# A change to a kernel

A Trainium2 kernel in Tile for eight cores. Each change is traced through the code before it is run; then its result is given, and at the end why.

## The inputs

From the reference program:

~~~python
kernel_name = 'mk_recurrent_d1_jaxref_r8_d548a4'
~~~

The reference program's inputs, by name, type and shape, before any split over the cores:

~~~text
L0_attn_X: bfloat16 [4, 1024, 128]
L0_attn_Wq: bfloat16 [128, 1024]
L0_attn_Wk: bfloat16 [128, 1024]
L0_attn_Wv: bfloat16 [128, 1024]
L0_attn_Wpost: bfloat16 [1024, 128]
L0_ffn_weight: bfloat16 [128, 128]
L0_ffn_bias: bfloat16 [128]
~~~

## The kernel

This version passes the check below.

~~~python
from concourse import mybir
import concourse.bass as bass
from concourse.masks import make_identity
from concourse.libnrt import PhysicalAddress, TRN2_NUM_CORES_PER_NODE as NODE
from concourse.kernels.custom_comms.mesh import tile_mesh_allgather_device
from concourse.kernels.custom_comms.operand import DstId, remote_transfer
from concourse.kernels.custom_comms.subchip_allgather import get_dma_mask_from_physical, logical_to_physical_core_id
F32 = mybir.dt.float32
BF = mybir.dt.bfloat16
F16 = mybir.dt.float16
I32 = mybir.dt.int32
AF = mybir.ActivationFunctionType
ALU = mybir.AluOpType
AX = mybir.AxisListType
ET = mybir.EngineType
SHIFT = 64.0
RMAX = 1e30
RMIN = 1e-33
NB = 8
NCH = 8 * NB
def input_shard_spec():
    return {"L0_attn_X": (("core_a", "core_b"), "hbm", None)}
def kernel(tc, ins, outs):
    nc = tc.nc
    out = outs[0]
    X = ins["L0_attn_X"]
    with (
        tc.sbuf_pool(name="c", bufs=1) as cp,
        tc.sbuf_pool(name="pp", bufs=12) as pp,
        tc.sbuf_pool(name="wk", bufs=2) as wp,
        tc.psum_pool(name="s", bufs=3) as sp,
        tc.psum_pool(name="a", bufs=1) as ap_,
        tc.manual_schedule(engines={ET.PE, ET.Activation, ET.DVE, ET.Pool, ET.SP}),
    ):
        x = cp.tile([128, 4, 128], BF, name="x")
        for h in range(2):
            nc.sync.dma_start(out=x[:, 2 * h : 2 * h + 2, :], in_=X[0, :, :].rearrange("(p t) d -> p t d", t=4)[:, 2 * h : 2 * h + 2, :])
        Wk = cp.tile([128, 1024], BF, name="Wk")
        Wq = cp.tile([128, 1024], BF, name="Wq")
        Wv = cp.tile([128, 1024], BF, name="Wv")
        Wp = cp.tile([128, NB, 128], BF, name="Wp")
        Wf = cp.tile([128, 128], BF, name="Wf")
        bz = cp.tile([128, 128], BF, name="bz")
        oh = cp.tile([128, 128], BF, name="oh")
        nc.scalar.dma_start(out=Wk[:, 0:256], in_=ins["L0_attn_Wk"][:, 0:256])
        nc.sync.dma_start(out=Wq[:, 0:256], in_=ins["L0_attn_Wq"][:, 0:256])
        nc.scalar.dma_start(out=Wv[:, 0:256], in_=ins["L0_attn_Wv"][:, 0:256])
        nc.sync.dma_start(out=Wk[:, 256:1024], in_=ins["L0_attn_Wk"][:, 256:1024])
        nc.sync.dma_start(out=Wq[:, 256:1024], in_=ins["L0_attn_Wq"][:, 256:1024])
        nc.sync.dma_start(out=Wv[:, 256:1024], in_=ins["L0_attn_Wv"][:, 256:1024])
        nc.sync.dma_start(out=Wf[:], in_=ins["L0_ffn_weight"][:, :])
        nc.sync.dma_start(out=Wp[:], in_=ins["L0_attn_Wpost"][:, :].rearrange("(k p) o -> p k o", p=128))
        rank = nc.sync.partition_id()
        warm = cp.tile([128, 512], BF, name="warm")
        nc.vector.memset(warm[:], 0.0)
        eps = cp.tile([128, 1], F32, name="eps")
        nc.vector.memset(eps[:], 1e-5)
        jk = cp.tile([128, 1], F32, name="jk")
        idt = cp.tile([128, 128], F16, name="idt")
        make_identity(nc, idt[:])
        V = [cp.tile([128, 4, 4, 66], F16, name=f"V{g}") for g in range(4)]
        Vo = [cp.tile([128, 4, 4, 66], F16, name=f"Vo{g}") for g in range(4)]
        K_ = [cp.tile([128, 512], F16, name=f"K{p}") for p in range(NB)]
        Q_ = [cp.tile([128, 512], F16, name=f"Q{p}") for p in range(NB)]
        Ko = [cp.tile([128, 512], F16, name=f"Ko{p}") for p in range(NB)]
        for g in range(4):
            nc.gpsimd.memset(V[g][:, :, :, 64:66], 1.0)
        wm = [ap_.tile([128, 2, 512], F32, name="A")]
        def dummy(n, w=512):
            for _ in range(n):
                nc.tensor.matmul(wm[0][:, 0, 0:w], lhsT=warm[:, 0:128], rhs=warm[:, 0:w], start=True, stop=True)
        dummy(8)
        shared = [t[:] for t in Ko] + [t[:] for t in Vo]
        cc_cm = tc.collective(replica_groups=[list(range(8))], shared_outs=shared, sems=9)
        cc = cc_cm.__enter__()
        SEM = {("K", 0): 0, ("V", 0): 1, ("K", 1): 2, ("K", 2): 3, ("V", 1): 3, ("K", 3): 4, ("K", 4): 5, ("V", 2): 5,
               ("K", 5): 6, ("K", 6): 7, ("V", 3): 7, ("K", 7): 8}
        sent = {}
        def exchange(key, src, dst):
            k = SEM[key]
            for arm in tc.SwitchCoreId([ET.Pool], n=NODE):
                pa = PhysicalAddress(arm.pa.node_id, arm.pa.rid, arm.pa.pnc ^ 1)
                cc.remote_dma_fused([remote_transfer(
                    dst_ids=[DstId(rid=pa.rid, pnc=pa.pnc)],
                    dma_engine_mask=get_dma_mask_from_physical(arm.pa.phys, pa.phys),
                    remote_sem=cc.sems[k].sem, src=src, dst=dst)])
            sent.setdefault(k, []).append(dst)
            if len(sent[k]) == list(SEM.values()).count(k):
                cc.wait_inc(cc.sems[k], 16 * len(sent[k]), acquire=sent[k])
        st = cp.tile([128, 4, 6], F32, name="st")
        mv = cp.tile([128, 4, 2], F32, name="mv")
        rs = cp.tile([128, 4], F32, name="rs")
        mr = cp.tile([128, 1], F32, name="mr")
        xn = cp.tile([128, 4, 128], F16, name="xn")
        xnT = cp.tile([128, 512], F16, name="xnT")
        bn = lambda t: nc.vector.bn_stats(out=st[:, t, :], in_=x[:, t, :])
        ag = lambda t: nc.vector.bn_aggr(out=mv[:, t, :], in_=st[:, t, :])
        sq = lambda h: nc.scalar.activation(rs[:, 2 * h : 2 * h + 2], mv[:, 2 * h : 2 * h + 2, 1], AF.Sqrt, bias=eps[:])
        rc = lambda h: nc.vector.reciprocal(rs[:, 2 * h : 2 * h + 2], rs[:, 2 * h : 2 * h + 2])
        ap = lambda t: nc.vector.tensor_scalar(out=xn[:, t, :], in0=x[:, t, :], scalar1=mv[:, t, 0:1], scalar2=rs[:, t : t + 1],
                                               op0=ALU.subtract, op1=ALU.mult)
        bn(0), bn(1), ag(0), ag(1), sq(0), bn(2), bn(3), ag(2), rc(0), ag(3), sq(1)
        nc.gpsimd.tensor_scalar(out=mr[:], in0=mv[:, 3:4, 0], scalar1=-1.0, scalar2=1.0, op0=ALU.mult, op1=ALU.mult)
        nc.scalar.activation(jk[:], eps[:], AF.Exp)
        ap(0), ap(1), rc(1), ap(2)
        nc.gpsimd.tensor_scalar(out=xn[:, 3, :], in0=x[:, 3, :], scalar1=mr[:], scalar2=rs[:, 3:4], op0=ALU.add, op1=ALU.mult)
        T0 = [sp.tile([128, 2, 128], F16, name="S") for _ in range(2)]
        for t in range(4):
            nc.tensor.transpose(T0[t // 2][:, t % 2, :], xn[:, t, :], idt[:])
        for h in range(2):
            nc.vector.tensor_copy(out=xnT[:, 256 * h : 256 * h + 256], in_=T0[h][:].rearrange("p t d -> p (t d)"))
        AT = cp.tile([128, NB, 512], F16, name="AT")
        R = cp.tile([128, NB, 2, 4], F32, name="R")
        st_ = {}
        def projKQ(p):
            wk, wq = Wk[:, p * 128 : p * 128 + 128], Wq[:, p * 128 : p * 128 + 128]
            S = sp.tile([128, 2, 512], F32, name="S")
            nc.tensor.matmul(S[:, 1, :], lhsT=wq, rhs=xnT[:], start=True, stop=True)
            nc.tensor.matmul(S[:, 0, :], lhsT=wk, rhs=xnT[:], start=True, stop=True)
            nc.vector.tensor_copy(out=Q_[p][:], in_=S[:, 1, :])
            nc.vector.tensor_copy(out=K_[p][:], in_=S[:, 0, :])
            exchange(("K", p), K_[p][:], Ko[p][:])
        def first_scores():
            wk, wq = Wk[:, 0:128], Wq[:, 0:128]
            SQ = sp.tile([128, 2, 512], F32, name="S")
            SK = ap_.tile([128, 2, 512], F32, name="A")
            S2 = sp.tile([128, 2, 512], F32, name="S")
            K, Q = K_[0], Q_[0]
            lo, hi = slice(0, 256), slice(256, 512)
            nc.tensor.matmul(SQ[:, 0, lo], lhsT=wq, rhs=xnT[:, lo], start=True, stop=True)
            nc.tensor.matmul(SK[:, 0, lo], lhsT=wk, rhs=xnT[:, lo], start=True, stop=True)
            nc.scalar.copy(Q[:, lo], SQ[:, 0, lo])
            nc.vector.tensor_copy(out=K[:, 0:128], in_=SK[:, 0, 0:128])
            nc.vector.tensor_copy(out=K[:, 128:256], in_=SK[:, 0, 128:256])
            nc.tensor.matmul(S2[:, 0, lo], lhsT=wq, rhs=xnT[:, hi], start=True, stop=True)
            nc.tensor.matmul(S2[:, 1, lo], lhsT=wk, rhs=xnT[:, hi], start=True, stop=True)
            nc.vector.tensor_copy(out=Q[:, hi], in_=S2[:, 0, lo])
            nc.vector.tensor_copy(out=K[:, hi], in_=S2[:, 1, lo])
            exchange(("K", 0), K[:], Ko[0][:])
            Sb = sp.tile([128, 2, 512], F32, name="S")
            Ph = []
            for kt in range(2):
                S = sp.tile([128, 2, 512], F32, name="S")
                for h in range(2):
                    hs = slice(64 * h, 64 * h + 64)
                    nc.tensor.matmul(S[:, h, lo], lhsT=K[hs, kt * 128 : kt * 128 + 128], rhs=Q[hs, lo], start=True, stop=True)
                P = cp.tile([128, 2, 256], BF, name=f"Ph{kt}")
                nc.scalar.activation(P[:], S[:, :, lo], AF.Exp, bias=-SHIFT, scale=0.125)
                Ph.append(P)
            for kt in range(2):
                for h in range(2):
                    hs = slice(64 * h, 64 * h + 64)
                    nc.tensor.matmul(Sb[:, h, kt * 256 : kt * 256 + 256], lhsT=K[hs, kt * 128 : kt * 128 + 128], rhs=Q[hs, hi], start=True, stop=True)
            Pb = pp.tile([128, 2, 512], BF, name="P")
            nc.scalar.activation(Pb[:], Sb[:], AF.Exp, bias=-SHIFT, scale=0.125)
            for kt in range(2):
                st_[kt] = [[Ph[kt][:, h, 0:128], Ph[kt][:, h, 128:256], Pb[:, h, kt * 256 : kt * 256 + 128], Pb[:, h, kt * 256 + 128 : kt * 256 + 256]]
                           for h in range(2)]
            wm[0] = ap_.tile([128, 2, 512], F32, name="A")
        def projV(S, g, half):
            for i in range(2):
                kt = 2 * half + i
                nc.tensor.matmul(S[:, i * 256 : i * 256 + 256], lhsT=xnT[:, kt * 128 : kt * 128 + 128],
                                 rhs=Wv[:, g * 256 : g * 256 + 256], start=True, stop=True)
        def evacV(S, g, half):
            Sv = S.rearrange("p (k h e) -> p k h e", k=2, e=64)
            nc.vector.tensor_copy(out=V[g][:, 2 * half : 2 * half + 2, :, 0:64], in_=Sv)
            if half == 1:
                exchange(("V", g), V[g][:], Vo[g][:])
        def scores(i):
            p, kt = divmod(i, 8)
            S = sp.tile([128, 1024], F32, name="S")
            for h in range(2):
                hs = slice(64 * h, 64 * h + 64)
                ks = slice((kt % 4) * 128, (kt % 4) * 128 + 128)
                K = (K_ if kt < 4 else Ko)[p][hs, ks]
                nc.tensor.matmul(S[:, h * 512 : h * 512 + 512], lhsT=K, rhs=Q_[p][hs, :], start=True, stop=True)
            P = pp.tile([128, 1024], BF, name="P")
            nc.scalar.activation(P[:], S[:], AF.Exp, bias=-SHIFT, scale=0.125)
            st_[i] = [[P[:, h * 512 + q * 128 : h * 512 + q * 128 + 128] for q in range(4)] for h in range(2)]
        def av(i):
            p, kt = divmod(i, 8)
            if kt == 0:
                st_[("A", p)] = ap_.tile([128, 2, 512], F32, name="A")
            A = st_[("A", p)]
            P = st_.pop(i)
            Vt = (V if kt < 4 else Vo)[p // 2]
            for h in range(2):
                for q in range(4):
                    nc.tensor.matmul(A[:, h, q * 65 : q * 65 + 65], lhsT=P[h][q],
                                     rhs=Vt[:, kt % 4, (2 * p + h) % 4, 0:65], start=(kt == 0 and q == 0),
                                     stop=kt == 7, skip_group_check=True)
            if kt == 7 and p < NB - 1:
                norm(p)
        def norm(p):
            A = st_.pop(("A", p))
            An = wp.tile([128, 4, 128], F16, name="An")
            Av = A[:, :, 0:260].rearrange("p h (q e) -> p h q e", e=65)
            nc.vector.reciprocal(R[:, p], Av[:, :, :, 64])
            nc.vector.tensor_tensor(out=An[:].rearrange("p q (h e) -> p h q e", h=2), in0=Av[:, :, :, 0:64],
                                    in1=R[:, p].unsqueeze(3).to_broadcast([128, 2, 4, 64]), op=ALU.mult)
            st_[("An", p)] = An
        def trans(T, p):
            An = st_.pop(("An", p))
            for t in range(4):
                nc.tensor.transpose(T[:, t * 128 : t * 128 + 128], An[:, t, :], idt[:])
        xf = cp.tile([128, 4, 128], F32, name="xf")
        nm = cp.tile([128, 4], F32, name="nm")
        g2 = cp.tile([128, 512], F32, name="g2")
        th = cp.tile([128, 512], F32, name="th")
        xp = cp.tile([128, 4, 128], BF, name="xp")
        xd = cp.tile([128, 4, 128], F16, name="xd")
        wd = cp.tile([128, 128], F16, name="wd")
        xdT = cp.tile([128, 5, 128], F16, name="xdT")
        ones = cp.tile([128, 128], BF, name="ones")
        fls = cp.tile([128, 8, 2], F32, name="fls")
        PIECES = ((0, 0, 64, 0, 0), (0, 64, 128, 1, 0), (1, 0, 64, 2, 0), (1, 64, 96, 3, 0), (1, 96, 128, 3, 64))
        every = [cp.tile([128, 8, 256], BF, name=f"every{c}") for c in range(4)]
        def rows(piece):
            tp, lo, hi, c, P0 = piece
            return slice(P0, P0 + 2 * (hi - lo))
        def cols(t, piece):
            tp, lo, hi, c, P0 = piece
            return t.rearrange("e (t q) -> e t q", t=4)[:, 2 * tp : 2 * tp + 2, lo:hi]
        xnP = cp.tile([128, 512], F16, name="xnP")
        xdP = cp.tile([128, 512], F16, name="xdP")
        def permute(dst, src):
            for piece in PIECES:
                c, r = piece[3], rows(piece)
                nc.gpsimd.tensor_copy(out=dst[:, c * 128 + r.start : c * 128 + r.stop].rearrange("e (t q) -> e t q", t=2), in_=cols(src, piece))
        def halves(piece):
            tp, lo, hi, c, P0 = piece
            n = hi - lo
            return [(half, slice(P0 + half * n, P0 + half * n + n)) for half in range(2)]
        def load_xp():
            xv = X[0, :, :].rearrange("(p t) d -> p t d", t=4)
            for piece in PIECES:
                tp, lo, hi, c, P0 = piece
                for half, r in halves(piece):
                    nc.sync.dma_start(out=xp[r, c, :], in_=xv[lo:hi, 2 * tp + half, :])
        def ffn_x():
            nc.gpsimd.tensor_scalar(out=nm[:], in0=mv[:, :, 0], scalar1=-1.0, scalar2=1.0, op0=ALU.mult, op1=ALU.mult)
            for t in range(4):
                nc.gpsimd.tensor_scalar(out=xf[:, t, :], in0=x[:, t, :], scalar1=nm[:, t : t + 1],
                                        scalar2=rs[:, t : t + 1], op0=ALU.add, op1=ALU.mult)
            nc.gpsimd.memset(ones[:], 1.0)
            nc.gpsimd.memset(bz[:], 0.0)
            nc.gpsimd.memset(oh[:], 0.0)
            nc.gpsimd.memset(oh[0:1, :], 1.0)
            nc.sync.dma_start(out=bz[0:1, :], in_=ins["L0_ffn_bias"][None, :])
        def clear():
            load_xp()
            permute(xnP, xnT[:])
            for e in every:
                nc.gpsimd.memset(e[:], 0.0)
        def quant(src, nb, dst, tag):
            mx = cp.tile([128, nb], F32, name="mx" + tag)
            sc = cp.tile([128, nb], F32, name="sc" + tag)
            rc = cp.tile([128, nb], F32, name="rc" + tag)
            y = cp.tile([128, nb, 32], F32, name="y" + tag)
            m = cp.tile([128, nb, 32], F32, name="m" + tag)
            z = cp.tile([128, nb, 32], F32, name="z" + tag)
            bc = lambda t: t[:].unsqueeze(2).to_broadcast([128, nb, 32])
            def q0():
                nc.vector.tensor_reduce(out=mx[:], in_=src, axis=AX.X, op=ALU.max, apply_absolute_value=True)
                nc.vector.tensor_scalar(out=sc[:], in0=mx[:], scalar1=1.0 / 7.5, scalar2=1e-30, op0=ALU.mult, op1=ALU.max)
                nc.vector.reciprocal(rc[:], sc[:])
                nc.gpsimd.tensor_tensor(out=y[:], in0=src, in1=bc(rc), op=ALU.mult)
            def q1():
                nc.vector.tensor_scalar(out=m[:].bitcast(I32), in0=y[:].bitcast(I32), scalar1=0x7F800000, scalar2=None,
                                        op0=ALU.bitwise_and)
                nc.vector.tensor_scalar(out=m[:], in0=m[:], scalar1=1.0, scalar2=1.5 * 2.0**20, op0=ALU.max, op1=ALU.mult)
                nc.vector.scalar_tensor_tensor(out=z[:], in0=y[:], scalar=-1e-6, in1=m[:], op0=ALU.add, op1=ALU.add)
                nc.gpsimd.tensor_tensor(out=z[:], in0=z[:], in1=m[:], op=ALU.subtract)
                nc.gpsimd.tensor_tensor(out=dst, in0=z[:], in1=bc(sc), op=ALU.mult)
            return q0, q1
        wq0, wq1 = quant(Wf[:].rearrange("p (b k) -> p b k", k=32), 4, wd[:].rearrange("p (b k) -> p b k", k=32), "w")
        xq0, xq1 = quant(xf[:].rearrange("p t (b k) -> p (t b) k", k=32), 16, xd[:].rearrange("p t (b k) -> p (t b) k", k=32), "x")
        def ffn_t(T):
            for t in range(4):
                nc.tensor.transpose(T[:, t * 128 : t * 128 + 128], xd[:, t, :], idt[:])
            nc.tensor.transpose(T[:, 512:640], wd[:], idt[:])
        def ffn_m():
            H = sp.tile([128, 4, 128], F32, name="S")
            for piece in PIECES:
                c, r = piece[3], rows(piece)
                nc.tensor.matmul(H[r, c, :], lhsT=xdP[:, c * 128 + r.start : c * 128 + r.stop], rhs=xdT[:, 4, :], start=c == 0 or piece[4] > 0, stop=False, skip_group_check=True)
                nc.tensor.matmul(H[r, c, :], lhsT=oh[:, 0 : r.stop - r.start], rhs=bz[:], start=False, stop=True, skip_group_check=True)
            silu2(H)
        def silu2(H):
            Hf = H[:].rearrange("p t d -> p (t d)")
            nc.scalar.activation(th[:], Hf, AF.Tanh, scale=0.5)
            nc.vector.scalar_tensor_tensor(out=g2[:], in0=th[:], scalar=1.0, in1=Hf, op0=ALU.add, op1=ALU.mult)
        first_scores()
        nxt = {"s": 2, "a": 0}
        def do_s():
            scores(nxt["s"])
            nxt["s"] += 1
        def do_a(lag):
            if nxt["a"] < nxt["s"] - lag:
                av(nxt["a"])
                nxt["a"] += 1
        def slotK(b):
            if b + 1 < NB:
                projKQ(b + 1)
            else:
                ffn_m()
        def slotT(b):
            S = sp.tile([128, 1024], F32, name="S")
            T = S[:, 0:256].bitcast(F16)
            if b > 0:
                trans(T, b - 1)
            if b < 6:
                projV(S[:, 512:1024], 1 + b // 2, b % 2)
            elif b == 6:
                FT = S[:, 512:832].bitcast(F16)
                ffn_t(FT)
            if b > 0:
                nc.vector.tensor_copy(out=AT[:, b - 1, :], in_=T)
            if b < 6:
                evacV(S[:, 512:1024], 1 + b // 2, b % 2)
            elif b == 6:
                nc.vector.tensor_copy(out=xdT[:], in_=FT.rearrange("p (t d) -> p t d", t=5))
                permute(xdP, xdT[:, 0:4, :].rearrange("e t q -> e (t q)"))
        extra = {(1, 0): wq0, (1, 3): wq1, (2, 0): xq0, (2, 8): xq1, (3, 4): clear}
        FIRST = "VsDDssKsasasT"
        PAT = "asassaaKsasasssaaT"
        def slotV():
            S = sp.tile([128, 1024], F32, name="S")
            projV(S[:, 0:512], 0, 0)
            projV(S[:, 512:1024], 0, 1)
            evacV(S[:, 0:512], 0, 0)
            evacV(S[:, 512:1024], 0, 1)
            ffn_x()
        for b in range(NB):
            n = 2 if b == 0 else 0
            for ch in FIRST if b == 0 else PAT:
                if ch == "s":
                    do_s()
                    n += 1
                elif ch == "a":
                    do_a(4 if b < NB - 1 else 3)
                elif ch == "K":
                    slotK(b)
                elif ch == "T":
                    slotT(b)
                elif ch == "V":
                    slotV()
                elif ch == "D":
                    dummy(1)
                f = extra.pop((b, n), None)
                if f:
                    f()
        cc_cm.__exit__(None, None, None)
        cc2_cm = tc.collective(replica_groups=[list(range(8))], shared_outs=[e[:] for e in every] + [fls[:]], sems=len(PIECES) + 1, stream="gather")
        cc2 = cc2_cm.__enter__()
        while nxt["a"] < NCH:
            do_a(0)
        wm[0] = sp.tile([128, 2, 512], F32, name="S")
        dummy(4)
        p = NB - 1
        A = st_.pop(("A", p))
        Av = A[:, :, 0:260].rearrange("p h (q e) -> p h q e", e=65)
        nc.vector.reciprocal(R[:, p], Av[:, :, :, 64])
        Ah = [cp.tile([128, 2, 128], F16, name=f"Ah{i}") for i in range(2)]
        for i in range(2):
            qs = slice(2 * i, 2 * i + 2)
            nc.vector.tensor_tensor(out=Ah[i][:].rearrange("p q (h e) -> p h q e", h=2), in0=Av[:, :, qs, 0:64],
                                    in1=R[:, p, :, qs].unsqueeze(3).to_broadcast([128, 2, 2, 64]), op=ALU.mult)
        rm = cp.tile([128, 2], F32, name="rm")
        fb = cp.tile([128, 2], BF, name="fb")
        fl = cp.tile([128, 2], F32, name="fl")
        Rf = R[:].rearrange("p b h q -> p (b h q)")
        nc.vector.tensor_reduce(out=rm[:, 0:1], in_=Rf, axis=AX.X, op=ALU.max)
        nc.vector.tensor_reduce(out=rm[:, 1:2], in_=Rf, axis=AX.X, op=ALU.min)
        for i in range(2):
            T = sp.tile([128, 2, 128], F16, name="S")
            for t in range(2):
                nc.tensor.transpose(T[:, t, :], Ah[i][:, t, :], idt[:])
            nc.vector.tensor_copy(out=AT[:, p, i * 256 : i * 256 + 256], in_=T[:].rearrange("p t q -> p (t q)"))
            if i == 0:
                nc.vector.tensor_single_scalar(out=fb[:, 0:1], in_=rm[:, 0:1], scalar=RMAX, op=ALU.is_gt)
                nc.vector.tensor_single_scalar(out=fb[:, 1:2], in_=rm[:, 1:2], scalar=RMIN, op=ALU.is_lt)
        def flag1():
            F = ap_.tile([128, 2], F32, name="A")
            nc.tensor.matmul(F[:], lhsT=ones[:], rhs=fb[:], start=True, stop=True)
            nc.vector.tensor_copy(out=fl[:], in_=F[:])
            cc2.remote_dma_broadcast_einops(fls[:], fl[:], remote_sem=cc2.sems[len(PIECES)], repeat="R p f -> S p R f")
            cc2.wait_inc(cc2.sems[len(PIECES)], 16, acquire=[fls[:]])
        G = cp.tile([128, NB, 4, 128], F16, name="G")
        res = [cp.tile([128, 128], BF, name=f"res{c}") for c in range(4)]
        def gelu_post(O, piece, groups, mid=None):
            tp, lo, hi, c, P0 = piece
            r = rows(piece)
            nc.tensor.matmul(O[r], lhsT=xnP[:, c * 128 + r.start : c * 128 + r.stop], rhs=idt[:], start=True, stop=False, skip_group_check=True)
            Av = AT[:].rearrange("e b (t q) -> e b t q", t=4)
            for i, (b0, b1) in enumerate(groups):
                nc.scalar.activation(G[:, b0:b1, c, r].rearrange("e b (t q) -> e b t q", t=2), Av[:, b0:b1, 2 * tp : 2 * tp + 2, lo:hi], AF.Gelu)
                if mid and i == 0:
                    mid()
                for p in range(b0, b1):
                    nc.tensor.matmul(O[r], lhsT=G[:, p, c, r], rhs=Wp[:, p, :], start=False, stop=p == NB - 1, skip_group_check=True)
        def finish(O, piece):
            c, r = piece[3], rows(piece)
            tmp = wp.tile([128, 128], F16, name="tmp")
            nc.vector.scalar_tensor_tensor(out=tmp[r], in0=O[r], scalar=0.5, in1=g2[r, c * 128 : c * 128 + 128], op0=ALU.mult, op1=ALU.mult)
            nc.vector.tensor_tensor(out=res[c][r], in0=tmp[r], in1=xp[r, c, :], op=ALU.add)
        cnt = cp.tile([128, 1], F32, name="cnt")
        ci = cp.tile([128, 1], I32, name="ci")
        GROUPS = (((0, 7), (7, 8)), ((0, 8),), ((0, 5), (5, 8)), ((0, 8),), ((0, 6), (6, 8)))
        for j, piece in enumerate(PIECES):
            O = sp.tile([128, 128], F32, name="S")
            gelu_post(O, piece, GROUPS[j], flag1 if j == 0 else None)
            finish(O, piece)
            if j == 1:
                nc.vector.tensor_reduce(out=cnt[:], in_=fls[:].rearrange("p r f -> p (r f)"), axis=AX.X, op=ALU.add)
                nc.vector.tensor_copy(out=ci[:], in_=cnt[:])
        for part in (range(len(PIECES)),):
            for arm in tc.SwitchCoreId([ET.Pool], n=4 * NODE):
                r = arm.logical % 8
                dst = logical_to_physical_core_id((arm.logical - r) % NODE, arm.node_id_4, trn_type="TRN2")
                pa = PhysicalAddress.from_phys(dst)
                mask = get_dma_mask_from_physical(arm.pa.phys, dst)
                bits = [1 << i for i in range(16) if mask >> i & 1]
                masks = [sum(bits[half::2]) for half in range(2)]
                for j in part:
                    tp, lo, hi, c, P0 = PIECES[j]
                    cc2.remote_dma_fused([remote_transfer(
                        dst_ids=[DstId(rid=pa.rid, pnc=pa.pnc)], dma_engine_mask=masks[half], remote_sem=cc2.sems[j].sem,
                        src=res[c][hr], dst=every[c][lo:hi, r, half * 128 : half * 128 + 128])
                        for half, hr in halves(PIECES[j])])
                if r == 0:
                    tot = 0
                    for q in range(8):
                        src = logical_to_physical_core_id((arm.logical + q) % NODE, arm.node_id_4, trn_type="TRN2")
                        tot += bin(get_dma_mask_from_physical(src, dst)).count("1")
                    for j in part:
                        tp, lo, hi, c, P0 = PIECES[j]
                        cc2.wait_inc(cc2.sems[j], tot, acquire=[every[c][lo:hi]])
        cc2_cm.__exit__(None, None, None)
        ov = out[:, :, :].rearrange("b (h p t) d -> p b h (t d)", h=2, t=4)
        def store(j, piece):
            tp, lo, hi = piece[:3]
            nc.sync.dma_start(out=ov[lo:hi, :, :, tp * 256 : tp * 256 + 256],
                              in_=every[piece[3]][lo:hi].rearrange("p (b h) f -> p b h f", h=2))
        with tc.If(rank == 0):
            for j, piece in enumerate(PIECES):
                store(j, piece)
        bad = nc.values_load(ci[0:1, 0:1], min_val=0, max_val=8192)
        with tc.If(bad > 0):
            for p in range(NB):
                An = wp.tile([128, 4, 128], F16, name="An")
                A = ap_.tile([128, 4, 2, 64], F32, name="A")
                sm = wp.tile([128, 4, 2], F32, name="fsm")
                for h in range(2):
                    hs = slice(64 * h, 64 * h + 64)
                    for t0 in (0, 2):
                        mx = wp.tile([128, 2], F32, name="fmx")
                        E = wp.tile([128, 2, 8, 128], F16, name="fE")
                        S2 = []
                        for u in range(2):
                            t = t0 + u
                            S = sp.tile([128, 2, 512], F32, name="S")
                            for i, K in enumerate((K_[p], Ko[p])):
                                nc.tensor.matmul(S[:, i, :], lhsT=Q_[p][hs, t * 128 : t * 128 + 128], rhs=K[hs, :], start=True, stop=True)
                            nc.vector.tensor_reduce(out=mx[:, u : u + 1], in_=S[:].rearrange("p i f -> p (i f)"), axis=AX.X, op=ALU.max)
                            S2.append(S)
                        nc.vector.tensor_scalar(out=mx[:], in0=mx[:], scalar1=-0.125, scalar2=None, op0=ALU.mult)
                        for u in range(2):
                            nc.scalar.activation(E[:, u].rearrange("p k q -> p (k q)"), S2[u][:].rearrange("p i f -> p (i f)"), AF.Exp,
                                                 bias=mx[:, u : u + 1], scale=0.125, accum_out=sm[:, t0 + u, h : h + 1])
                        ET_ = sp.tile([128, 2, 8, 128], F16, name="S")
                        for u in range(2):
                            for kt in range(8):
                                nc.tensor.transpose(ET_[:, u, kt, :], E[:, u, kt, :], idt[:])
                        Es = wp.tile([128, 2, 8, 128], F16, name="fEs")
                        nc.vector.tensor_copy(out=Es[:], in_=ET_[:])
                        for u in range(2):
                            for kt in range(8):
                                nc.tensor.matmul(A[:, t0 + u, h, :], lhsT=Es[:, u, kt, :],
                                                 rhs=(V if kt < 4 else Vo)[p // 2][:, kt % 4, (2 * p + h) % 4, 0:64],
                                                 start=kt == 0 and u == 0 and t0 == 0 and h == 0, stop=kt == 7, skip_group_check=True)
                nc.vector.reciprocal(sm[:], sm[:])
                nc.vector.tensor_tensor(out=An[:].rearrange("p q (h e) -> p q h e", h=2), in0=A[:],
                                        in1=sm[:].unsqueeze(3).to_broadcast([128, 4, 2, 64]), op=ALU.mult)
                T = sp.tile([128, 512], F16, name="S")
                for t in range(4):
                    nc.tensor.transpose(T[:, t * 128 : t * 128 + 128], An[:, t, :], idt[:])
                nc.vector.tensor_copy(out=AT[:, p, :], in_=T[:])
            H = sp.tile([128, 4, 128], F32, name="S")
            for t in range(4):
                nc.tensor.matmul(H[:, t, :], lhsT=xdT[:, t, :], rhs=xdT[:, 4, :], start=t == 0, stop=False, skip_group_check=True)
                nc.tensor.matmul(H[:, t, :], lhsT=oh[:], rhs=bz[:], start=False, stop=True, skip_group_check=True)
            silu2(H)
            AG = G[:].rearrange("e b t q -> e b (t q)")
            nc.scalar.activation(AG, AT[:], AF.Gelu)
            resf = cp.tile([128, 4, 128], BF, name="resf")
            evf = cp.tile([128, 8, 512], BF, name="evf")
            for t in range(4):
                O = sp.tile([128, 128], F32, name="S")
                nc.tensor.matmul(O[:], lhsT=xnT[:, t * 128 : t * 128 + 128], rhs=idt[:], start=True, stop=False)
                for p in range(NB):
                    nc.tensor.matmul(O[:], lhsT=AG[:, p, t * 128 : t * 128 + 128], rhs=Wp[:, p, :], start=False, stop=p == NB - 1)
                tmp = wp.tile([128, 128], F16, name="tmp")
                nc.vector.scalar_tensor_tensor(out=tmp[:], in0=O[:], scalar=0.5, in1=g2[:, t * 128 : t * 128 + 128], op0=ALU.mult, op1=ALU.mult)
                nc.vector.tensor_tensor(out=resf[:, t, :], in0=tmp[:], in1=x[:, t, :], op=ALU.add)
            tile_mesh_allgather_device(tc, evf[:], resf[:].rearrange("p t d -> p (t d)"), "R p f -> S p R f", replica_groups=[list(range(8))])
            nc.sync.dma_start(out=ov, in_=evf[:].rearrange("p (b h) f -> p b h f", h=2))
~~~

## The check

Each version is built for the chip and then run in the instruction-level simulator with its race detector on. The run must end, and the outputs must be finite and agree with the reference within bounds. A version can fail by a data race, a semaphore race, a deadlock, NaN or inf, wrong values, a read of memory that it has not written, or a refusal by the build. The simulator fills memory that was never written with NaN and refuses most reads of bytes that still belong to an earlier tile. Tile gives a tile its slot at its first write; tiles of one tag take their slots in the order in which the code first writes them, while other ready work may be reordered; a deadlock over slots is found when the kernel is built.

## Change 1, to the kernel above

~~~diff
--- before.py
+++ after.py
@@ -28,8 +28,9 @@
         tc.sbuf_pool(name="c", bufs=1) as cp,
         tc.sbuf_pool(name="pp", bufs=12) as pp,
         tc.sbuf_pool(name="wk", bufs=2) as wp,
-        tc.psum_pool(name="s", bufs=3) as sp,
+        tc.psum_pool(name="s", bufs=2) as sp,
         tc.psum_pool(name="a", bufs=1) as ap_,
+        tc.psum_pool(name="x", bufs=1) as xp_,
         tc.manual_schedule(engines={ET.PE, ET.Activation, ET.DVE, ET.Pool, ET.SP}),
     ):
         x = cp.tile([128, 4, 128], BF, name="x")
@@ -65,10 +66,10 @@
         Ko = [cp.tile([128, 512], F16, name=f"Ko{p}") for p in range(NB)]
         for g in range(4):
             nc.gpsimd.memset(V[g][:, :, :, 64:66], 1.0)
-        wm = [ap_.tile([128, 2, 512], F32, name="A")]
+        wm = [ap_.tile([128, 512], F32, name="A")]
         def dummy(n, w=512):
             for _ in range(n):
-                nc.tensor.matmul(wm[0][:, 0, 0:w], lhsT=warm[:, 0:128], rhs=warm[:, 0:w], start=True, stop=True)
+                nc.tensor.matmul(wm[0][:, 0:w], lhsT=warm[:, 0:128], rhs=warm[:, 0:w], start=True, stop=True)
         dummy(8)
         shared = [t[:] for t in Ko] + [t[:] for t in Vo]
         cc_cm = tc.collective(replica_groups=[list(range(8))], shared_outs=shared, sems=9)
@@ -110,96 +111,117 @@
         for h in range(2):
             nc.vector.tensor_copy(out=xnT[:, 256 * h : 256 * h + 256], in_=T0[h][:].rearrange("p t d -> p (t d)"))
         AT = cp.tile([128, NB, 512], F16, name="AT")
+        Ah = [cp.tile([128, 2, 128], F16, name=f"Ah{i}") for i in range(2)]
         R = cp.tile([128, NB, 2, 4], F32, name="R")
         st_ = {}
-        def projKQ(p):
-            wk, wq = Wk[:, p * 128 : p * 128 + 128], Wq[:, p * 128 : p * 128 + 128]
-            S = sp.tile([128, 2, 512], F32, name="S")
-            nc.tensor.matmul(S[:, 1, :], lhsT=wq, rhs=xnT[:], start=True, stop=True)
-            nc.tensor.matmul(S[:, 0, :], lhsT=wk, rhs=xnT[:], start=True, stop=True)
-            nc.vector.tensor_copy(out=Q_[p][:], in_=S[:, 1, :])
-            nc.vector.tensor_copy(out=K_[p][:], in_=S[:, 0, :])
+        def projQ(p, pool=xp_, tag="X"):
+            S = pool.tile([128, 512], F32, name=tag)
+            nc.tensor.matmul(S[:], lhsT=Wq[:, p * 128 : p * 128 + 128], rhs=xnT[:], start=True, stop=True)
+            nc.vector.tensor_copy(out=Q_[p][:], in_=S[:])
+        def projK(p):
+            S = xp_.tile([128, 512], F32, name="X")
+            nc.tensor.matmul(S[:], lhsT=Wk[:, p * 128 : p * 128 + 128], rhs=xnT[:], start=True, stop=True)
+            nc.vector.tensor_copy(out=K_[p][:], in_=S[:])
             exchange(("K", p), K_[p][:], Ko[p][:])
+        def score(dst, u):
+            p, h, kt = u
+            hs = slice(64 * h, 64 * h + 64)
+            ks = slice((kt % 4) * 128, (kt % 4) * 128 + 128)
+            nc.tensor.matmul(dst, lhsT=(K_ if kt < 4 else Ko)[p][hs, ks], rhs=Q_[p][hs, :], start=True, stop=True)
+        def expo(S, units):
+            n = len(units)
+            P = pp.tile([128, 3, 512], BF, name="P")
+            nc.scalar.activation(P[:, 0:n, :], S[:, 0:n, :], AF.Exp, bias=-SHIFT, scale=0.125)
+            for i, u in enumerate(units):
+                st_[u] = [P[:, i, q * 128 : q * 128 + 128] for q in range(4)]
+        def scores(units):
+            S = sp.tile([128, 3, 512], F32, name="S")
+            for i, u in enumerate(units):
+                score(S[:, i, :], u)
+            expo(S, units)
         def first_scores():
             wk, wq = Wk[:, 0:128], Wq[:, 0:128]
-            SQ = sp.tile([128, 2, 512], F32, name="S")
-            SK = ap_.tile([128, 2, 512], F32, name="A")
-            S2 = sp.tile([128, 2, 512], F32, name="S")
+            SQ = sp.tile([128, 512], F32, name="S")
+            SK = ap_.tile([128, 512], F32, name="A")
+            S2 = xp_.tile([128, 512], F32, name="X")
             K, Q = K_[0], Q_[0]
             lo, hi = slice(0, 256), slice(256, 512)
-            nc.tensor.matmul(SQ[:, 0, lo], lhsT=wq, rhs=xnT[:, lo], start=True, stop=True)
-            nc.tensor.matmul(SK[:, 0, lo], lhsT=wk, rhs=xnT[:, lo], start=True, stop=True)
-            nc.scalar.copy(Q[:, lo], SQ[:, 0, lo])
-            nc.vector.tensor_copy(out=K[:, 0:128], in_=SK[:, 0, 0:128])
-            nc.vector.tensor_copy(out=K[:, 128:256], in_=SK[:, 0, 128:256])
-            nc.tensor.matmul(S2[:, 0, lo], lhsT=wq, rhs=xnT[:, hi], start=True, stop=True)
-            nc.tensor.matmul(S2[:, 1, lo], lhsT=wk, rhs=xnT[:, hi], start=True, stop=True)
-            nc.vector.tensor_copy(out=Q[:, hi], in_=S2[:, 0, lo])
-            nc.vector.tensor_copy(out=K[:, hi], in_=S2[:, 1, lo])
+            nc.tensor.matmul(SQ[:, lo], lhsT=wq, rhs=xnT[:, lo], start=True, stop=True)
+            nc.tensor.matmul(SK[:, lo], lhsT=wk, rhs=xnT[:, lo], start=True, stop=True)
+            nc.scalar.copy(Q[:, lo], SQ[:, lo])
+            nc.vector.tensor_copy(out=K[:, 0:128], in_=SK[:, 0:128])
+            nc.vector.tensor_copy(out=K[:, 128:256], in_=SK[:, 128:256])
+            nc.tensor.matmul(S2[:, lo], lhsT=wq, rhs=xnT[:, hi], start=True, stop=True)
+            nc.tensor.matmul(S2[:, hi], lhsT=wk, rhs=xnT[:, hi], start=True, stop=True)
+            nc.vector.tensor_copy(out=Q[:, hi], in_=S2[:, lo])
+            nc.vector.tensor_copy(out=K[:, hi], in_=S2[:, hi])
             exchange(("K", 0), K[:], Ko[0][:])
-            Sb = sp.tile([128, 2, 512], F32, name="S")
+            Y = sp.tile([128, 3, 512], F32, name="S")
             Ph = []
             for kt in range(2):
-                S = sp.tile([128, 2, 512], F32, name="S")
                 for h in range(2):
                     hs = slice(64 * h, 64 * h + 64)
-                    nc.tensor.matmul(S[:, h, lo], lhsT=K[hs, kt * 128 : kt * 128 + 128], rhs=Q[hs, lo], start=True, stop=True)
+                    nc.tensor.matmul(Y[:, kt, 256 * h : 256 * h + 256], lhsT=K[hs, kt * 128 : kt * 128 + 128], rhs=Q[hs, lo], start=True, stop=True)
                 P = cp.tile([128, 2, 256], BF, name=f"Ph{kt}")
-                nc.scalar.activation(P[:], S[:, :, lo], AF.Exp, bias=-SHIFT, scale=0.125)
+                nc.scalar.activation(P[:].rearrange("p h q -> p (h q)"), Y[:, kt, :], AF.Exp, bias=-SHIFT, scale=0.125)
                 Ph.append(P)
+            Sb = sp.tile([128, 3, 512], F32, name="S")
             for kt in range(2):
                 for h in range(2):
                     hs = slice(64 * h, 64 * h + 64)
                     nc.tensor.matmul(Sb[:, h, kt * 256 : kt * 256 + 256], lhsT=K[hs, kt * 128 : kt * 128 + 128], rhs=Q[hs, hi], start=True, stop=True)
-            Pb = pp.tile([128, 2, 512], BF, name="P")
-            nc.scalar.activation(Pb[:], Sb[:], AF.Exp, bias=-SHIFT, scale=0.125)
+            Pb = pp.tile([128, 3, 512], BF, name="P")
+            nc.scalar.activation(Pb[:, 0:2, :], Sb[:, 0:2, :], AF.Exp, bias=-SHIFT, scale=0.125)
             for kt in range(2):
-                st_[kt] = [[Ph[kt][:, h, 0:128], Ph[kt][:, h, 128:256], Pb[:, h, kt * 256 : kt * 256 + 128], Pb[:, h, kt * 256 + 128 : kt * 256 + 256]]
-                           for h in range(2)]
-            wm[0] = ap_.tile([128, 2, 512], F32, name="A")
+                for h in range(2):
+                    st_[(0, h, kt)] = [Ph[kt][:, h, 0:128], Ph[kt][:, h, 128:256],
+                                       Pb[:, h, kt * 256 : kt * 256 + 128], Pb[:, h, kt * 256 + 128 : kt * 256 + 256]]
+            score(Y[:, 2, :], (0, 0, 2))
+            Va = ap_.tile([128, 512], F32, name="A")
+            projV(Va, 0, 0)
+            evacV(Va, 0, 0)
+            score(Y[:, 0, :], (0, 1, 2))
+            score(Y[:, 1, :], (0, 0, 3))
+            expo(Y, ((0, 1, 2), (0, 0, 3), (0, 0, 2)))
+            Vb = xp_.tile([128, 512], F32, name="X")
+            projV(Vb, 0, 1)
+            evacV(Vb, 0, 1)
+            ffn_x()
         def projV(S, g, half):
             for i in range(2):
                 kt = 2 * half + i
                 nc.tensor.matmul(S[:, i * 256 : i * 256 + 256], lhsT=xnT[:, kt * 128 : kt * 128 + 128],
                                  rhs=Wv[:, g * 256 : g * 256 + 256], start=True, stop=True)
         def evacV(S, g, half):
-            Sv = S.rearrange("p (k h e) -> p k h e", k=2, e=64)
+            Sv = S[:].rearrange("p (k h e) -> p k h e", k=2, e=64)
             nc.vector.tensor_copy(out=V[g][:, 2 * half : 2 * half + 2, :, 0:64], in_=Sv)
             if half == 1:
                 exchange(("V", g), V[g][:], Vo[g][:])
-        def scores(i):
-            p, kt = divmod(i, 8)
-            S = sp.tile([128, 1024], F32, name="S")
-            for h in range(2):
-                hs = slice(64 * h, 64 * h + 64)
-                ks = slice((kt % 4) * 128, (kt % 4) * 128 + 128)
-                K = (K_ if kt < 4 else Ko)[p][hs, ks]
-                nc.tensor.matmul(S[:, h * 512 : h * 512 + 512], lhsT=K, rhs=Q_[p][hs, :], start=True, stop=True)
-            P = pp.tile([128, 1024], BF, name="P")
-            nc.scalar.activation(P[:], S[:], AF.Exp, bias=-SHIFT, scale=0.125)
-            st_[i] = [[P[:, h * 512 + q * 128 : h * 512 + q * 128 + 128] for q in range(4)] for h in range(2)]
-        def av(i):
-            p, kt = divmod(i, 8)
+        def av(u):
+            p, h, kt = u
             if kt == 0:
-                st_[("A", p)] = ap_.tile([128, 2, 512], F32, name="A")
-            A = st_[("A", p)]
-            P = st_.pop(i)
+                st_["A"] = ap_.tile([128, 512], F32, name="A")
+            A = st_["A"]
+            P = st_.pop(u)
             Vt = (V if kt < 4 else Vo)[p // 2]
-            for h in range(2):
-                for q in range(4):
-                    nc.tensor.matmul(A[:, h, q * 65 : q * 65 + 65], lhsT=P[h][q],
-                                     rhs=Vt[:, kt % 4, (2 * p + h) % 4, 0:65], start=(kt == 0 and q == 0),
-                                     stop=kt == 7, skip_group_check=True)
-            if kt == 7 and p < NB - 1:
-                norm(p)
-        def norm(p):
-            A = st_.pop(("A", p))
-            An = wp.tile([128, 4, 128], F16, name="An")
-            Av = A[:, :, 0:260].rearrange("p h (q e) -> p h q e", e=65)
-            nc.vector.reciprocal(R[:, p], Av[:, :, :, 64])
-            nc.vector.tensor_tensor(out=An[:].rearrange("p q (h e) -> p h q e", h=2), in0=Av[:, :, :, 0:64],
-                                    in1=R[:, p].unsqueeze(3).to_broadcast([128, 2, 4, 64]), op=ALU.mult)
-            st_[("An", p)] = An
+            for q in range(4):
+                nc.tensor.matmul(A[:, q * 65 : q * 65 + 65], lhsT=P[q], rhs=Vt[:, kt % 4, (2 * p + h) % 4, 0:65],
+                                 start=(kt == 0 and q == 0), stop=kt == 7, skip_group_check=True)
+            if kt == 7:
+                norm(p, h)
+        def norm(p, h):
+            A = st_.pop("A")
+            Av = A[:, 0:260].rearrange("p (q e) -> p q e", e=65)
+            nc.vector.reciprocal(R[:, p, h], Av[:, :, 64])
+            if p < NB - 1:
+                if h == 0:
+                    st_[("An", p)] = wp.tile([128, 4, 128], F16, name="An")
+                outs_ = [(st_[("An", p)], slice(0, 4))]
+            else:
+                outs_ = [(Ah[i], slice(2 * i, 2 * i + 2)) for i in range(2)]
+            for o, qs in outs_:
+                nc.vector.tensor_tensor(out=o[:, :, 64 * h : 64 * h + 64], in0=Av[:, qs, 0:64],
+                                        in1=R[:, p, h, qs].unsqueeze(2).to_broadcast([128, qs.stop - qs.start, 64]), op=ALU.mult)
         def trans(T, p):
             An = st_.pop(("An", p))
             for t in range(4):
@@ -281,7 +303,7 @@
                 nc.tensor.transpose(T[:, t * 128 : t * 128 + 128], xd[:, t, :], idt[:])
             nc.tensor.transpose(T[:, 512:640], wd[:], idt[:])
         def ffn_m():
-            H = sp.tile([128, 4, 128], F32, name="S")
+            H = xp_.tile([128, 4, 128], F32, name="X")
             for piece in PIECES:
                 c, r = piece[3], rows(piece)
                 nc.tensor.matmul(H[r, c, :], lhsT=xdP[:, c * 128 + r.start : c * 128 + r.stop], rhs=xdT[:, 4, :], start=c == 0 or piece[4] > 0, stop=False, skip_group_check=True)
@@ -292,81 +314,73 @@
             nc.scalar.activation(th[:], Hf, AF.Tanh, scale=0.5)
             nc.vector.scalar_tensor_tensor(out=g2[:], in0=th[:], scalar=1.0, in1=Hf, op0=ALU.add, op1=ALU.mult)
         first_scores()
-        nxt = {"s": 2, "a": 0}
-        def do_s():
-            scores(nxt["s"])
-            nxt["s"] += 1
-        def do_a(lag):
-            if nxt["a"] < nxt["s"] - lag:
-                av(nxt["a"])
-                nxt["a"] += 1
-        def slotK(b):
+        order = [(0, 1, 3)] + [(0, 0, kt) for kt in range(4, 8)]
+        for p in range(1, NB):
+            for i in range(8):
+                order += [(p, 0, i), (p - 1, 1, 4 + i) if i < 4 else (p, 1, i - 4)]
+        order += [(NB - 1, 1, kt) for kt in range(4, 8)]
+        sizes = [3] * 5 + [2]
+        sizes += [3] * ((len(order) - 2 - sum(sizes)) // 3) + [2]
+        groups = []
+        for n in sizes:
+            groups.append(order[:n])
+            order = order[n:]
+        assert not order
+        done = {u: -2 for u in st_}
+        avo = [(p, h, kt) for p in range(NB) for h in range(2) for kt in range(8)]
+        def some_av(lim, now):
+            while lim > 0 and avo and done.get(avo[0], 999) <= now:
+                u = avo.pop(0)
+                av(u)
+                lim -= 1
+                if u[1:] == (1, 7) and u[0] < NB - 1:
+                    at(now + 3, slotT, u[0])
+                if u[2] == 7 and lim < 100:
+                    break
+        def slotV(g, half):
+            S = xp_.tile([128, 512], F32, name="X")
+            projV(S, g, half)
+            evacV(S, g, half)
+        def slotT(p):
+            T = xp_.tile([128, 512], F16, name="X")
+            trans(T, p)
+            nc.vector.tensor_copy(out=AT[:, p, :], in_=T[:])
+        def slotF():
+            FT = xp_.tile([128, 640], F16, name="X")
+            ffn_t(FT)
+            nc.vector.tensor_copy(out=xdT[:], in_=FT[:].rearrange("p (t d) -> p t d", t=5))
+            permute(xdP, xdT[:, 0:4, :].rearrange("e t q -> e (t q)"))
+        aux = {}
+        def at(j, f, *a):
+            aux.setdefault(j, []).append((f, a))
+        at(0, projQ, 1, ap_, "A"), at(0, projK, 1), at(1, slotV, 1, 0)
+        for b in range(1, NB):
+            j = 2 if b == 1 else next(i for i, g in enumerate(groups) if (b, 0, 0) in g)
             if b + 1 < NB:
-                projKQ(b + 1)
+                at(j, projQ, b + 1), at(j + 1, projK, b + 1)
             else:
-                ffn_m()
-        def slotT(b):
-            S = sp.tile([128, 1024], F32, name="S")
-            T = S[:, 0:256].bitcast(F16)
-            if b > 0:
-                trans(T, b - 1)
+                at(j + 1, ffn_m)
             if b < 6:
-                projV(S[:, 512:1024], 1 + b // 2, b % 2)
+                at(j + 2, slotV, 1 + b // 2, b % 2)
             elif b == 6:
-                FT = S[:, 512:832].bitcast(F16)
-                ffn_t(FT)
-            if b > 0:
-                nc.vector.tensor_copy(out=AT[:, b - 1, :], in_=T)
-            if b < 6:
-                evacV(S[:, 512:1024], 1 + b // 2, b % 2)
-            elif b == 6:
-                nc.vector.tensor_copy(out=xdT[:], in_=FT.rearrange("p (t d) -> p t d", t=5))
-                permute(xdP, xdT[:, 0:4, :].rearrange("e t q -> e (t q)"))
-        extra = {(1, 0): wq0, (1, 3): wq1, (2, 0): xq0, (2, 8): xq1, (3, 4): clear}
-        FIRST = "VsDDssKsasasT"
-        PAT = "asassaaKsasasssaaT"
-        def slotV():
-            S = sp.tile([128, 1024], F32, name="S")
-            projV(S[:, 0:512], 0, 0)
-            projV(S[:, 512:1024], 0, 1)
-            evacV(S[:, 0:512], 0, 0)
-            evacV(S[:, 512:1024], 0, 1)
-            ffn_x()
-        for b in range(NB):
-            n = 2 if b == 0 else 0
-            for ch in FIRST if b == 0 else PAT:
-                if ch == "s":
-                    do_s()
-                    n += 1
-                elif ch == "a":
-                    do_a(4 if b < NB - 1 else 3)
-                elif ch == "K":
-                    slotK(b)
-                elif ch == "T":
-                    slotT(b)
-                elif ch == "V":
-                    slotV()
-                elif ch == "D":
-                    dummy(1)
-                f = extra.pop((b, n), None)
-                if f:
-                    f()
+                at(j + 2, slotF)
+        at(3, wq0), at(5, wq1), at(7, xq0), at(12, xq1), at(14, clear)
+        for j, g in enumerate(groups):
+            scores(g)
+            for u in g:
+                done[u] = j
+            if j > 0:
+                some_av(4, j - 2)
+            for f, a in aux.pop(j, ()):
+                f(*a)
+        assert not aux, aux
         cc_cm.__exit__(None, None, None)
         cc2_cm = tc.collective(replica_groups=[list(range(8))], shared_outs=[e[:] for e in every] + [fls[:]], sems=len(PIECES) + 1, stream="gather")
         cc2 = cc2_cm.__enter__()
-        while nxt["a"] < NCH:
-            do_a(0)
-        wm[0] = sp.tile([128, 2, 512], F32, name="S")
+        some_av(1000, len(groups))
+        p = NB - 1
+        wm[0] = sp.tile([128, 512], F32, name="S")
         dummy(4)
-        p = NB - 1
-        A = st_.pop(("A", p))
-        Av = A[:, :, 0:260].rearrange("p h (q e) -> p h q e", e=65)
-        nc.vector.reciprocal(R[:, p], Av[:, :, :, 64])
-        Ah = [cp.tile([128, 2, 128], F16, name=f"Ah{i}") for i in range(2)]
-        for i in range(2):
-            qs = slice(2 * i, 2 * i + 2)
-            nc.vector.tensor_tensor(out=Ah[i][:].rearrange("p q (h e) -> p h q e", h=2), in0=Av[:, :, qs, 0:64],
-                                    in1=R[:, p, :, qs].unsqueeze(3).to_broadcast([128, 2, 2, 64]), op=ALU.mult)
         rm = cp.tile([128, 2], F32, name="rm")
         fb = cp.tile([128, 2], BF, name="fb")
         fl = cp.tile([128, 2], F32, name="fl")
@@ -382,7 +396,7 @@
                 nc.vector.tensor_single_scalar(out=fb[:, 0:1], in_=rm[:, 0:1], scalar=RMAX, op=ALU.is_gt)
                 nc.vector.tensor_single_scalar(out=fb[:, 1:2], in_=rm[:, 1:2], scalar=RMIN, op=ALU.is_lt)
         def flag1():
-            F = ap_.tile([128, 2], F32, name="A")
+            F = xp_.tile([128, 2], F32, name="X")
             nc.tensor.matmul(F[:], lhsT=ones[:], rhs=fb[:], start=True, stop=True)
             nc.vector.tensor_copy(out=fl[:], in_=F[:])
             cc2.remote_dma_broadcast_einops(fls[:], fl[:], remote_sem=cc2.sems[len(PIECES)], repeat="R p f -> S p R f")
~~~

### Trace

1. The hunks in order.
- Pools: `s` goes from 3 to 2 buffers, tag S now up to `[128, 3, 512]` F32; `a` has tag A of `[128, 512]`; new pool `x` has tag X, 1 buffer.
- `wm` and `dummy` lose an index.
- `projKQ` splits into `projQ`/`projK`, and `score`, `expo` and `scores(units)` work on (p, h, kt) units, with P tiles of `[128, 3, 512]`.
- `first_scores` puts both heads of one kt in one 512-column row of `Y`, and also does V group 0 and three more units.
- `av` and `norm` go per head; `Ah` moves up.
- `ffn_m` takes H from X.
- The pattern strings become `order`, `groups`, `aux` and `some_av`; the tail loses its own normalisation.
- `flag1` takes F from X.

2. PSUM space. S is 3 x 2 KiB = 3 banks, times 2 = 6; A is 1; X is 1. The total is 8, exactly the 8 banks per partition. In the fallback, `A` is `[128, 4, 2, 64]` F32 = 2048 B, one bank; `ET_` is 4096 B, inside three banks. The two S tiles held in `S2` fill both slots, and `ET_` is first written after the Exps that read them, so no cycle arises there.

3. SBUF space. P grows by 1 KiB times 12. The constant tiles come to about 121 KB, `wk` about 19 KB, P 36 KB: near 177 KB against about 208 KiB. It fits with a wide margin.

4. Are all units generated? The first block gives (0,0,0), (0,1,0), (0,0,1), (0,1,1), (0,0,2), (0,1,2), (0,0,3), which is 7. `order` has 1 + 4 + 7*16 + 4 = 121. `sizes` begins with 17 units, then (121 - 2 - 17)//3 = 34 threes, then 2: 121. There are 41 groups and `assert not order` holds.

5. Are Q and K written before their scores? Group 0 is (0,1,3), (0,0,4), (0,0,5); group 1 holds (1,0,0). `at(0, projQ, 1, ap_, "A"), at(0, projK, 1)` run after group 0's scores and before group 1's. Units (p,0,0) fall in groups 1, 7, 12, 18, 23, 28, 34; pair p+1 is projected at j and j+1 of pair p's group (2 and 3 for b = 1), always ahead. K7 is made at 29 and read from 34.

6. Exchange waits. Semaphore 3 is shared by K2 (aux 3) and V1 half 1 (aux 4), so `cc.wait_inc(... acquire=sent[k])` is written at 4; Ko[2] is first read by (2,0,4) in group 10. Semaphore 5: K4 at 13, V2 at 14, read after 18. Semaphore 7: K6 at 24, V3 at 25, read after 28. Every acquire is written before its reads, and the counts still follow `len(sent[k])`.

7. Does `some_av` keep pace, and does `slotT` always run? j=1 (now -1): (0,0,0..3). j=2: two. j=3: two, break. j=4: (0,1,0..3). j=5: three. j=6: (0,1,7), `slotT` at 7. Pair 1 ends at j=11 and pair 2 at 17. Pair 4 ends at 27. Pair 6 has its last unit (6,1,7) in group 36, so it is consumed at j=38 and `slotT(6)` is set at 39, below 41. `assert not aux` holds, and AT columns 0 to 6 are written.

8. Slot cycles? P tiles: unit (1,1,0) of group 4 is consumed at j=9, (2,1,0) of group 10 at 15; lags stay well under 12. Tag A: warm, SK, Va, `projQ(1)`, then one head at a time, each released by `norm` before the next head's first write. Tag X holds one tile at a time, evacuated right after it. Tag S in `first_scores`: SQ, Y, Sb in SQ's slot, group 0 in Sb's slot after its Exp. No instruction waits on a later one.

9. `norm` operands. For p=7, `Ah[i][:, :, 64h:64h+64]` takes `Av[:, qs, 0:64]`, both `[128, 2, 64]`; two heads fill all 128 columns. The only PSUM input is `Av`. R[:, 7, h] is written before `rm` is reduced. Accumulation: `start=(kt == 0 and q == 0)` clears the bank once per head; later q columns overwrite, then add. Sound.

10. Row tiles against banks. In steady state `score` has `lhsT=...[hs, ks]` on 64 partitions, 0 to 63 for h=0 and 64 to 127 for h=1, so the two heads are different row tiles. `scores` gives each unit its own `S[:, i, :]`, one whole bank. Two heads next to each other therefore write separate banks, and a bank is reused only after the Exp.

11. The same question for `Y`. The removed line wrote `S[:, h, lo]`: head 0 in bank 0, head 1 in bank 1. The new line writes `Y[:, kt, 256 * h : 256 * h + 256]`. For kt=0, h=0 uses rows 0 to 63 and columns 0:256 of Y's bank 0 (bytes 0 to 1023); h=1 uses rows 64 to 127 and columns 256:512 of the same bank 0 (bytes 1024 to 2047). All four quadrants are written by both. The kt=1 pair does the same in bank 1.

12. Does anything order the pair? They are neighbours on TensorE, with no read between; the Exp comes after both. Operands K[:, lo] and Q[:, lo] are ready for both, so the second gains no wait of its own. The Trainium skill's TensorE page says matmuls on different row groups run concurrently, starting about 4 ns apart, against some 100 ns of streaming at N=256. Its PSUM page says different row tiles may not access one bank at the same time, that software must synchronise them, and that two such writes of one tiling mode in one bank x quadrant raise `PSUM_COLLISION`. Queue order between two TensorE writes does not cover this case. It is a bank conflict.

13. Other places in `first_scores`. `Sb[:, h, ...]` keeps one head per bank. `score(Y[:, 0, :], (0, 1, 2))` rewrites bank 0 only after the Exp that read it, which follows both earlier matmuls. S2's two halves use all 128 rows, one row tile. `expo(Y, ((0,1,2), (0,0,3), (0,0,2)))` matches banks 0, 1, 2. These are clean.

14. Weighing. Schedule, slots, counts and values hold up. The one fault is the two heads' matmuls into one bank of `Y`, twice, early on every core, adjacent with nothing between. It should be reported as an unordered PSUM bank access before any output is compared. The remaining doubt is whether the detector tracks row tiles in a bank.

Verdict before the run: it fails with a data race (chance of passing: 23 in 100).

### Result

The version failed with a data race.

~~~text
concourse.bass_interp.WorkerRaceCondition: Worker process crashed during simulation: 1 (exit code 1), 2 (exit code 1), 3 (exit code 1), 4 (exit code 1), 5 (exit code 1), 6 (exit code 1), 7 (exit code 1), 8 (exit code 1)
Worker 1 raised bass_rust.PsumBankConflict: PSUM bank conflict (core 0): PE WRITE(S_398) and the earlier PE WRITE(S_398) both use PSUM bank 3, partitions 0-31, and nothing orders them: the earlier instruction is PE instruction #34 and engine PE is only synchronized with PE instructions through #28. PSUM collision: two Tensor Engine matmuls from different row tiles (stationary operands at SBUF partitions 0 and 64, tiling mode 64x128) write the same PSUM bank quadrant (partitions 0-127 and 0-127) without ordering. The PE array runs different row tiles of one tiling mode concurrently; on trn2 thi [cut]
Prior Instruction I-399 :  PE Matmult wait:S[Activation_88]>=4 out=[dt.float32@S_398_set:[[1536, 128], [1, 256]]] in=[dt.float16@Q0_160_set:[[512, 64], [1, 256]], dt.float16@K0_152_set:[[512, 64], [1, 128]]] start_tensor_calc=True stop_tensor_calc=True tile_size=(64, 128) tile_position=(0, 0) ldweights=False  layer=timed_kernel
Current Instruction I-400 :  PE Matmult out=[dt.float32@S_398_set+256:[[1536, 128], [1, 256]]] in=[dt.float16@Q0_160_set+32768:[[512, 64], [1, 256]], dt.float16@K0_152_set+32768:[[512, 64], [1, 128]]] start_tensor_calc=True stop_tensor_calc=True tile_size=(64, 128) tile_position=(64, 0) ldweights=False  update:S[PE_88]+=2 layer=timed_kernel
Prior Instruction Traceback:
File "kernel.py", line 316, in kernel
first_scores()
File "kernel.py", line 164, in first_scores
nc.tensor.matmul(Y[:, kt, 256 * h : 256 * h + 256], lhsT=K[hs, kt * 128 : kt * 128 + 128], rhs=Q[hs, lo], start=True, stop=True)
~~~

## Trying a fix

Steps 11 and 12 found it: I-399 and I-400 are the h=0 and h=1 matmuls into `Y[:, kt, ...]`, tile positions (0, 0) and (64, 0), both in bank 3, with PE synchronized only through #28. The repair gives each head its own bank, as `Sb` does.

~~~diff
--- before.py
+++ after.py
@@ -162,7 +162,7 @@
                 for h in range(2):
                     hs = slice(64 * h, 64 * h + 64)
-                    nc.tensor.matmul(Y[:, kt, 256 * h : 256 * h + 256], lhsT=K[hs, kt * 128 : kt * 128 + 128], rhs=Q[hs, lo], start=True, stop=True)
+                    nc.tensor.matmul(Y[:, h, kt * 256 : kt * 256 + 256], lhsT=K[hs, kt * 128 : kt * 128 + 128], rhs=Q[hs, lo], start=True, stop=True)
                 P = cp.tile([128, 2, 256], BF, name=f"Ph{kt}")
-                nc.scalar.activation(P[:].rearrange("p h q -> p (h q)"), Y[:, kt, :], AF.Exp, bias=-SHIFT, scale=0.125)
+                nc.scalar.activation(P[:], Y[:, 0:2, kt * 256 : kt * 256 + 256], AF.Exp, bias=-SHIFT, scale=0.125)
                 Ph.append(P)
             Sb = sp.tile([128, 3, 512], F32, name="S")
~~~

Head 0 now writes only bank 0 of `Y` and head 1 only bank 1, so each bank sees one row tile until the second Exp has read both; the later `score` calls follow that Exp. `P` keeps its layout by head, and no space is added. The new risk is that kt=1 writes banks which the first Exp reads, though Tile orders two engines on one bank. A fault hidden later in the rewritten schedule weighs more. Chance of passing: 83 in 100.

The patched version passed the check.

The pass confirms the cause in the simulator; the patched version was not run on a chip. The patch cures the fault: heads share no bank of `Y` until the second Exp has read both. With it the kt = 1 matmuls write banks that the first Exp reads, so they wait for that Exp. Writing all four matmuls before the two Exps would avoid that wait, but would hold the first Exp back. The two changed lines were tested only together. Of the later `score` calls, only those into banks 0 and 1 of `Y` have to wait for the second Exp; the call into `Y[:, 2, :]` need not, since no early matmul or Exp touches that bank.

## Why change 1 failed

The rule that decides is the one on the Trainium skill's PSUM page, cited in step 12: conflicts go by bank and quadrant, so disjoint columns protect nothing. Before the change, `S[:, h, lo]` gave each head its own bank.

A chip would be harmed. The same page measured error 1004 for two row tiles writing one bank quadrant at 4 or more fp32 columns per matmul; here there are 256. This kernel on a chip: not run.

The trace in hindsight. The verdict before the run was right. Steps 11 and 12 decided it, and both hold. The counts in steps 4 to 7 (7 and 121 units, 41 groups, `slotT(6)` at 39) recount the same. The result settles the doubt in step 14: the detector does track row tiles within a bank. The patched version passed with only the two `Y` lines altered, which bears out in the simulator what the trace concluded on slots, counts and values.

To carry over. When PSUM tiles are repacked, check that two matmuls of one tiling mode with stationary operands at different start partitions, such as 0 and 64, never write one bank quadrant without a wait or an explicit drain between them, even in disjoint columns.
